# Completion waits among Pool instructions and between the two TensorE row halves in a hand-synchronised group-norm and 7x7 convolution kernel

A Trainium2 kernel in raw Bass, reviewed for correctness before it was run.

## The reference

~~~python
import numpy as np
import jax
import jax.numpy as jnp
def _softmax(x, axis=-1):
    return jax.nn.softmax(x, axis=axis)
def _gelu(x):
    return jax.nn.gelu(x, approximate=True)
def _silu(x):
    return jax.nn.silu(x)
def _sigmoid(x):
    return jax.nn.sigmoid(x)
def _layernorm(x, axis=-1, eps=1e-05):
    m = jnp.mean(x, axis=axis, keepdims=True)
    v = jnp.var(x, axis=axis, keepdims=True)
    return (x - m) / jnp.sqrt(v + eps)
def _scatter_add(tgt, idx, src, axis=0):
    return tgt.at[idx].add(src)
def _segment_sum(src, seg, n):
    return jax.ops.segment_sum(src, seg, n)
kernel_name = 'mk_conv_preact_d1_conv_nchw128_r4_14a504'
def setup_inputs(seed: int=0):
    np.random.seed(seed)
    _w = jnp.asarray
    def _rec_inputs():
        import jax
        import jax.numpy as jnp
        _gk = jax.random.key(seed)
        x = -0.0003957 + 1 * jax.random.normal(jax.random.fold_in(_gk, 1), (32, 32, 56, 56), jnp.float32)
        return x
    x = _rec_inputs()
    def _L0_conv_setup():
        import jax, jax.numpy as jnp
        import numpy as np
        DILATED_KS = (7, 7)
        SCALING = 1.0
        GROUPS = 1
        STRIDE = (1, 1)
        PADDING = (3, 3)
        def construct_kernel(weight, P):
            Hk, Wk = DILATED_KS
            lim_h, lim_w = (Hk // 2, Wk // 2)
            O, Cg, K = weight.shape
            ph = jnp.clip(P[0] * SCALING, -lim_h, lim_h) + lim_h
            pw = jnp.clip(P[1] * SCALING, -lim_w, lim_w) + lim_w
            ih = jnp.floor(ph).astype(jnp.int32)
            iw = jnp.floor(pw).astype(jnp.int32)
            rh = ph - ih
            rw = pw - iw
            cidx = jnp.broadcast_to(jnp.arange(Cg)[:, None], (Cg, K))
            kern = jnp.zeros((O, Cg, Hk, Wk), dtype=weight.dtype)
            corners = [(0, 0, (1 - rh) * (1 - rw)), (0, 1, (1 - rh) * rw), (1, 0, rh * (1 - rw)), (1, 1, rh * rw)]
            for di, dj, frac in corners:
                kern = kern.at[:, cidx, ih + di, iw + dj].add(weight * frac[None], mode='drop')
            return kern
        key = jax.random.key(seed)
        k1, k2, k3, k4 = jax.random.split(key, 4)
        x = jax.random.normal(k1, (32, 32, 56, 56), dtype=jnp.float32)
        weight = jax.random.normal(k2, (32, 32, 9), dtype=jnp.float32) * 0.05
        P = jax.random.normal(k3, (2, 32, 9), dtype=jnp.float32)
        bias = jax.random.normal(k4, (32,), dtype=jnp.float32) * 0.05
        return {'x': x, 'weight': weight, 'P': P, 'bias': bias}
    _L0_conv_all = _L0_conv_setup()
    _L0_conv_in = {k: v for k, v in _L0_conv_all.items() if k in ('weight', 'P', 'bias')}
    del _L0_conv_all
    return {'x': x, 'L0_conv_weight': _L0_conv_in['weight'], 'L0_conv_P': _L0_conv_in['P'], 'L0_conv_bias': _L0_conv_in['bias']}
def reference(x, L0_conv_weight, L0_conv_P, L0_conv_bias):
    import jax
    import jax.numpy as jnp
    def _L0_conv_ref(x, weight, P, bias):
        import jax, jax.numpy as jnp
        import numpy as np
        DILATED_KS = (7, 7)
        SCALING = 1.0
        GROUPS = 1
        STRIDE = (1, 1)
        PADDING = (3, 3)
        def construct_kernel(weight, P):
            Hk, Wk = DILATED_KS
            lim_h, lim_w = (Hk // 2, Wk // 2)
            O, Cg, K = weight.shape
            ph = jnp.clip(P[0] * SCALING, -lim_h, lim_h) + lim_h
            pw = jnp.clip(P[1] * SCALING, -lim_w, lim_w) + lim_w
            ih = jnp.floor(ph).astype(jnp.int32)
            iw = jnp.floor(pw).astype(jnp.int32)
            rh = ph - ih
            rw = pw - iw
            cidx = jnp.broadcast_to(jnp.arange(Cg)[:, None], (Cg, K))
            kern = jnp.zeros((O, Cg, Hk, Wk), dtype=weight.dtype)
            corners = [(0, 0, (1 - rh) * (1 - rw)), (0, 1, (1 - rh) * rw), (1, 0, rh * (1 - rw)), (1, 1, rh * rw)]
            for di, dj, frac in corners:
                kern = kern.at[:, cidx, ih + di, iw + dj].add(weight * frac[None], mode='drop')
            return kern
        kern = construct_kernel(weight, P)
        out = jax.lax.conv_general_dilated(x, kern, window_strides=STRIDE, padding=[(PADDING[0], PADDING[0]), (PADDING[1], PADDING[1])], dimension_numbers=('NCHW', 'OIHW', 'NCHW'), feature_group_count=GROUPS)
        return out + bias[None, :, None, None]
    def _gn(v, G=32, eps=1e-05):
        B_, C_, H_, W_ = v.shape
        g = v.reshape(B_, G, C_ // G, H_, W_)
        m = jnp.mean(g, axis=(2, 3, 4), keepdims=True)
        s = jnp.var(g, axis=(2, 3, 4), keepdims=True)
        return ((g - m) / jnp.sqrt(s + eps)).reshape(v.shape)
    def _ln_c(v, eps=1e-06):
        m = jnp.mean(v, axis=1, keepdims=True)
        s = jnp.var(v, axis=1, keepdims=True)
        return (v - m) / jnp.sqrt(s + eps)
    def _ln_t(v, eps=1e-05):
        m = jnp.mean(v, axis=-1, keepdims=True)
        s = jnp.var(v, axis=-1, keepdims=True)
        return (v - m) / jnp.sqrt(s + eps)
    def _to_tokens(v):
        B_, C_, H_, W_ = v.shape
        return v.reshape(B_, C_, H_ * W_).transpose(0, 2, 1)
    def _from_tokens(t, like):
        B_, C_, H_, W_ = like.shape
        return t.transpose(0, 2, 1).reshape(B_, C_, H_, W_)
    x = x + _L0_conv_ref(_gn(x), L0_conv_weight, L0_conv_P, L0_conv_bias)
    return x
_drawn_inputs = setup_inputs
def setup_inputs(seed=0):
    import zlib
    import numpy as np
    out = dict(_drawn_inputs(seed))
    spreads = {}
    factors = {}
    for name, (base, spread) in spreads.items():
        noise = np.random.default_rng([zlib.crc32(name.encode()), seed]).standard_normal(out[name].shape)
        drawn = base * np.exp(spread * noise) if base else spread * noise
        out[name] = jnp.asarray(drawn.astype(out[name].dtype))
    for name, factor in factors.items():
        out[name] = (out[name] * factor).astype(out[name].dtype)
    return out
~~~

## The kernel before

This version failed with a data race:

~~~text
RaceCondition: Serialization hazard (Pool instruction with Q7 core 6 writing SBUF partitions 96-111 then Pool instruction with Q7 core 0 writing SBUF partitions 96-111): the earlier instruction is Pool instruction #37 and engine Pool is only synchronized with Pool instructions through #31 when the current instruction issues; two Q7 cores both reading, or both writing, the same 16 SBUF partitions at the same time can corrupt data and hang the Pool engine (seen on trn2 hardware). Make the Pool engine wait for the earlier instruction's completion before it issues the current one.
Earlier instruction:
I-1995 :  PL Memset out=[dt.float16@xs_set+9090:[[17280, 128], [480, 18], [1, 30]]] mode=Const constant=0  update:S[edges_zeroed]++1
Current instruction:
I-1998 :  PL TensorScalarPtr wait:S[newton]>=6 out=[dt.float32@xn_set+368641:[[3840, 32], [960, 2], [32, 14], [1, 28]]] in=[dt.float32@xraw_set+602112:[[6272, 32], [1, 2], [2, 392]], dt.float32@scale_set+192:[[2, 32], [1, 1]], dt.float32@offset_set+192:[[2, 32], [1, 1]]] op0=AluOpType.mult reverse0=False op1=AluOpType.add reverse1=False apply_transpose=False is_tensor_scalar_addr=False is_scalar_tensor_tensor=False is_tensor_tensor_scan=False negate_second_output=False  update:S[last_group_normalised]++1
~~~

~~~python
import concourse.bass as bass
from concourse import mybir
from contextlib import ExitStack
BATCH, CH, SIDE = 32, 32, 56
TAPS = 7
POINTS = 9
GROUPS = 4
ROWS = SIDE // GROUPS
PER = 2
UNITS = BATCH // PER
PLANE = ROWS * SIDE
PAD = TAPS // 2
WPAD = 64
QW = SIDE // 4
QS = QW + 1
N = PER * ROWS * QW
SLOTS = ROWS + 1
XLINES = PER * SLOTS
HALF = 64
X_SCALE = 256.0
W_SCALE = 2048.0
EPS = 1e-5
RING = 4
WINDOW = (0, 1, 2, 3)
LAG = 14
STREAMS = [(1, 1), (1, 0), (1, 2), (0, 1), (0, 0), (0, 2), (2, 1), (2, 0), (2, 2)]
NS = len(STREAMS)
BATCHES = [(0, 1), (1, 2), (3, 1), (4, 2), (6, 1), (7, 2)]
DIFFS = 4
NORMS = 2
OUTS = 7
NEWTON = 6
DMA = 16
LOAD = PER * GROUPS * DMA
CHUNKS = 3
CP = CH * CHUNKS
def build(nc, x, weight, P, bias, out):
    fp32 = mybir.dt.float32
    fp16 = mybir.dt.float16
    i32 = mybir.dt.int32
    ALU = mybir.AluOpType
    ACT = mybir.ActivationFunctionType
    AX = mybir.AxisListType
    ctx = ExitStack()
    with ctx:
        def sb(name, shape, dt):
            return ctx.enter_context(nc.sbuf_tensor(name, shape, dt))
        def ps(name, shape):
            return ctx.enter_context(nc.psum_tensor(name, shape, fp32))
        def sem(name):
            return ctx.enter_context(nc.semaphore(name))
        xraw = sb("xraw", [128, RING * PER, PLANE], fp32)
        photo = sb("photo", [128, 2, PER, PLANE], fp32)
        junk = sb("junk", [128, 2, PER, PLANE], fp16)
        moments = sb("moments", [128, 2 * PER], fp32)
        ssq = moments[:, 0:PER]
        xsum = moments[:, PER:2 * PER]
        negmean = sb("negmean", [128, PER], fp32)
        var = sb("var", [128, PER], fp32)
        std = sb("std", [128, PER], fp32)
        rinv = sb("rinv", [128, PER], fp32)
        rtmp = sb("rtmp", [128, PER], fp32)
        scale = sb("scale", [128, PER], fp32)
        offset = sb("offset", [128, PER], fp32)
        xn = sb("xn", [128, 2, 2, XLINES, WPAD // 2], fp32)
        d = sb("d", [128, 2, XLINES, WPAD // 2], fp32)
        e = sb("e", [128, 3, 2, XLINES, QS], fp32)
        xs = sb("xs", [128, 2, NS, 2, SLOTS + 1, QS, PER], fp16)
        m11 = sb("m11", [128, N], fp32)
        eo = sb("eo", [128, N, 2], fp32)
        part = sb("part", [128, 2, N, 2], fp32)
        result = sb("result", [128, 2, PER * PLANE], fp32)
        wnat = sb("wnat", [CH, CH * POINTS], fp32)
        pts = sb("pts", [CP, 2, CHUNKS], fp32)
        offs = sb("offs", [CP, 24], fp32)
        hat = sb("hat", [CP, CHUNKS, 24], fp32)
        ident = sb("ident", [CH, CH], fp32)
        eye = sb("eye", [128, 128], fp32)
        fold = sb("fold", [128, 128], fp32)
        own = sb("own", [CP, CH], fp32)
        diag = sb("diag", [CP, CHUNKS, 16, CH], fp32)
        cols = sb("cols", [CP, CHUNKS, 8, CH], fp32)
        kern = sb("kern", [128, 4, 2, 2, HALF], fp32)
        sums4 = sb("sums4", [128, 5, 2, 2, HALF], fp32)
        w = sb("w", [128, 2, NS, 2, 2, HALF], fp16)
        wx = sb("wx", [128, 2, NS, 2, 2, HALF], fp16)
        wmax = sb("wmax", [CH, 1], fp32)
        srow = sb("srow", [1, 5], fp32)
        scales = sb("scales", [128, 3], fp32)
        biascol = sb("biascol", [128, 1], fp32)
        ones = sb("ones", [1, 128], fp32)
        unused = sb("unused", [1, 1], fp32)
        zeros = sb("zeros", [128, 512], fp16)
        ps_eo = ps("ps_eo", [128, 2, 512])
        ps_x = ps("ps_x", [128, 2, 512])
        ps_y = ps("ps_y", [128, 2, 512])
        ps_s = ps("ps_s", [128, 512])
        ps_stat = ps("ps_stat", [128, 512])
        var_ps = ps_stat[:, 0:PER]
        mean_ps = ps_stat[:, PER:2 * PER]
        x_loaded = [sem(f"x_loaded_{r}") for r in range(RING)]
        stored = [sem("stored_even"), sem("stored_odd")]
        weights_loaded = sem("weights_loaded")
        points_loaded = sem("points_loaded")
        bias_loaded = sem("bias_loaded")
        photo_loaded = [sem("photo_loaded_even"), sem("photo_loaded_odd")]
        filters_exchanged = sem("filters_exchanged")
        sum_ready = sem("sum_ready")
        negmean_ready = sem("negmean_ready")
        ssq_ready = sem("ssq_ready")
        folded = sem("folded")
        var_ready = sem("var_ready")
        std_ready = sem("std_ready")
        newton = sem("newton")
        normalised = sem("normalised")
        last_group_normalised = sem("last_group_normalised")
        differenced = sem("differenced")
        hi_ready = sem("hi_ready")
        lo_ready = sem("lo_ready")
        conv_done = sem("conv_done")
        m11_ready = sem("m11_ready")
        seeded = sem("seeded")
        combined = sem("combined")
        eye_built = sem("eye_built")
        own_built = sem("own_built")
        fold_built = sem("fold_built")
        offs_built = sem("offs_built")
        ones_built = sem("ones_built")
        ident_built = sem("ident_built")
        zeros_built = sem("zeros_built")
        xn_zeroed = sem("xn_zeroed")
        edges_zeroed = sem("edges_zeroed")
        hats = sem("hats")
        diag_ready = sem("diag_ready")
        cols_ready = sem("cols_ready")
        weights_turned = sem("weights_turned")
        wmax_ready = sem("wmax_ready")
        wmax_row = sem("wmax_row")
        srow_step = sem("srow_step")
        scales_in_psum = sem("scales_in_psum")
        scales_ready = sem("scales_ready")
        kern_in_psum = sem("kern_in_psum")
        kern_ready = sem("kern_ready")
        filt_summed = sem("filt_summed")
        whi_ready = sem("whi_ready")
        wlo_ready = sem("wlo_ready")
        marked = sem("marked")
        block = ctx.enter_context(nc.Block())
        def image(r, m):
            return xraw[:, r * PER + m, :]
        def dram_rows(t, u, m, g):
            return t[bass.ds(u * PER + m, 1), :, GROUPS - 1 - g::GROUPS, :].rearrange("m c n w -> (m c) n w")
        def fetch(queue, u, r, m, g):
            queue.dma_start(image(r, m)[32 * g:32 * g + 32, :].rearrange("c (n w) -> c n w", w=SIDE),
                            dram_rows(x, u, m, (2 - g) % GROUPS)).then_inc(x_loaded[r], DMA)
        def mean_fold(u):
            return (1, 3)[u] if isinstance(u, int) and u < 2 else u + 2
        def var_fold(u):
            return 2 if isinstance(u, int) and u == 0 else u + 3
        def put(queue, u, par, m, g):
            queue.dma_start(dram_rows(out, u, m, g),
                            result[32 * g:32 * g + 32, par, PLANE * m:PLANE * (m + 1)].rearrange(
                                "c (n w) -> c n w", w=SIDE)).then_inc(stored[par], DMA)
        def last_store(queue, first):
            queue.wait_ge(combined, OUTS * UNITS)
            for m in range(PER):
                for g in (first, first + 2):
                    put(queue, UNITS - 1, (UNITS - 1) % 2, m, g)
        def width(s):
            return QS - 1 if STREAMS[s] in ((1, 1), (1, 2), (2, 1), (2, 2)) else QS
        def stream(s, par, count):
            i, j = STREAMS[s]
            if j != 1:
                return e[:, i].rearrange("p s (m n) q -> p s m (n q)", m=PER)
            src = xn[:, par, 0] if i == 1 else d[:, i // 2]
            return src[:, :, 1:2 * width(s):2].rearrange("p (m n) q -> p m n q", m=PER)
        def halves(par, n, s, count):
            if count == 1:
                return xs[:, par, s, n, 0:SLOTS, 0:width(s)].rearrange("p n q m -> p m n q")
            return xs[:, par, s:s + count, n, 0:SLOTS].rearrange("p s n q m -> p s m (n q)")
        def both(ap, step):
            return bass.AP(tensor=ap.tensor, offset=ap.offset, ap=[ap.ap[0], [step, 2], *ap.ap[1:]])
        def bank(s):
            if s in (0, 3, 6):
                return ps_s[:, 0:N]
            return {1: ps_eo, 4: ps_x, 7: ps_y}[s - (s % 3 == 2)][:, (s % 3) - 1, 0:N]
        def pair_of(t):
            return t[:, :, 0:N].rearrange("p k n -> p n k")
        def two_phases(flat, k):
            return flat.rearrange("p (n k) -> p n k", k=4)[:, :, k::2]
        SUMS = [((1, 2), 0, 1), ((3, 4), 3, 3)]
        PURE = [(0, 4), (1, 7)]
        def filters(n):
            if n == 0:
                return sums4[:, 4:5], slice(0, 1)
            if n == 1:
                return sums4[:, 0:2], slice(1, 3)
            if n == 2:
                return kern[:, 0::2], slice(4, 6)
            if n == 3:
                return sums4[:, 2:4], slice(3, 7, 3)
            return kern[:, 1::2], slice(7, 9)
        FILTER_STEPS = 5
        FILTER_OF = (1, 2, 2, 4, 3, 3, 4, 5, 5)
        def flat(ap):
            return ap.rearrange("p s a b c -> p s (a b c)")
        @block.sync
        def _(sp):
            def load(u, r, groups=range(GROUPS)):
                for m in range(PER):
                    for g in groups:
                        fetch(sp, u, r, m, g)
            def store(u, par):
                sp.wait_ge(combined, OUTS * u + OUTS)
                for m in range(PER):
                    for g in range(GROUPS):
                        put(sp, u, par, m, g)
            load(0, 0, (0, 1))
            load(1, 1)
            sp.dma_start(biascol[:, :], bias.rearrange("(a c b) -> a c b", a=1, b=1)
                         .broadcast_to([GROUPS, CH, 1])).then_inc(bias_loaded, DMA)
            load(2, 2)
            load(3, 3)
            sp.wait_ge(wlo_ready, FILTER_STEPS)
            for a in (0, HALF):
                sp.dma_start(wx[a:a + HALF].rearrange("p n s a b c -> p (n s a b c)"),
                             w[HALF - a:2 * HALF - a].rearrange("p n s a b c -> p (n s a b c)")
                             ).then_inc(filters_exchanged, DMA)
            with sp.Fori(0, UNITS // RING - 1) as it:
                for h in range(RING):
                    u = it * RING + h
                    sp.wait_ge(normalised, NORMS * u + NORMS)
                    sp.wait_ge(last_group_normalised, NORMS * u + NORMS)
                    load(u + RING, h)
                    store(u, h % 2)
            for u in range(UNITS - RING, UNITS - 1):
                store(u, u % 2)
            last_store(sp, 0)
            for par in range(2):
                sp.wait_ge(stored[par], LOAD * (UNITS // 2))
        @block.scalar
        def _(act):
            for m in range(PER):
                for g in (2, 3):
                    fetch(act, 0, 0, m, g)
            act.wait_ge(ones_built, 1)
            act.activation(unused[:, :], ones[:, 0:1], ACT.Sqrt)
            def sums(u, r, nth):
                act.wait_ge(x_loaded[r], LOAD * (nth + 1))
                if not isinstance(u, int) or u > 0:
                    act.wait_ge(folded, mean_fold(u - 1))
                for m in range(PER):
                    last = act.activation(junk[:, r % 2, m, :], image(r, m), ACT.Identity, accum_out=xsum[:, m:m + 1])
                last.then_inc(sum_ready, 1)
            def squares(u, r):
                act.wait_ge(negmean_ready, u + 1)
                if not isinstance(u, int) or u > 0:
                    act.wait_ge(folded, var_fold(u - 1))
                for m in range(PER):
                    last = act.activation(junk[:, r % 2, m, :], image(r, m), ACT.Square, bias=negmean[:, m:m + 1],
                                          accum_out=ssq[:, m:m + 1])
                last.then_inc(ssq_ready, 1)
            def root(u):
                act.wait_ge(var_ready, u + 1)
                act.activation(std[:, :], var[:, :], ACT.Sqrt).then_inc(std_ready, 1)
            def normalise(u, r, first=False):
                act.wait_ge(newton, NEWTON * (u + 1))
                if not first:
                    act.wait_ge(differenced, DIFFS * (u - 1))
                    act.wait_ge(hi_ready, NS * (u - 1))
                    act.wait_ge(lo_ready, NS * (u - 1))
                for m in range(PER):
                    act.activation(xn[0:96, r % 2, :, SLOTS * m + 1:SLOTS * m + 1 + ROWS, 1:1 + SIDE // 2],
                                   image(r, m)[0:96, :].rearrange("p (n w k) -> p k n w", n=ROWS, k=2),
                                   ACT.Identity, bias=offset[0:96, m:m + 1],
                                   scale=scale[0:96, m:m + 1]).then_inc(normalised, 1)
            def high(u, par, s, count, first=False):
                if s == 0:
                    act.wait_ge(normalised, NORMS * (u + 1))
                    act.wait_ge(last_group_normalised, NORMS * (u + 1))
                else:
                    act.wait_ge(differenced, DIFFS * u + {1: 1, 3: 2, 4: 3, 6: 2, 7: 4}[s])
                if not first:
                    act.wait_ge(conv_done, NS * (u - 2) + s + count)
                act.activation(halves(par, 0, s, count), stream(s, par, count), ACT.Copy).then_inc(hi_ready, count)
            def middle(u, first=False):
                act.wait_ge(conv_done, NS * u + 1)
                if not first:
                    act.wait_ge(combined, OUTS * (u - 1) + 1)
                act.activation(m11[:, :], bank(0), ACT.Identity, bias=biascol[:, 0:1],
                               scale=scales[:, 1:2]).then_inc(m11_ready, 1)
            def seed(u, par, k, nth, first=False):
                if first:
                    act.wait_ge(marked, k + 1)
                else:
                    act.wait_ge(combined, OUTS * (u - 1) + (4, 7)[k])
                act.wait_ge(photo_loaded[par], LOAD * (nth + 1))
                act.activation(pair_of((ps_x, ps_y)[k]).rearrange("p (n m) k -> p m n k", m=PER),
                               photo[:, par].rearrange("p m (n k) -> p m n k", k=4)[:, :, :, k::2],
                               ACT.Copy, scale=scales[:, 2:3]).then_inc(seeded, 1)
            def step(u, h, nth, half, nxt, stats, early, first=False):
                a = 1 - h % 2
                if nxt:
                    high(u + 1, a, *BATCHES[0], first=first)
                if stats:
                    squares(u + 2, (h + 2) % RING)
                if nxt:
                    high(u + 1, a, *BATCHES[1], first=first)
                middle(u, first)
                seed(u, h % 2, 0, half, first)
                if early:
                    sums(u + 3, (h + 3) % RING, nth)
                if nxt:
                    for batch in BATCHES[2:]:
                        high(u + 1, a, *batch, first=first)
                seed(u, h % 2, 1, half, first)
                if stats:
                    root(u + 2)
                    normalise(u + 2, (h + 2) % RING)
            sums(0, 0, 0)
            squares(0, 0)
            root(0)
            act.wait_ge(xn_zeroed, 6)
            normalise(0, 0, first=True)
            def filter_high(n):
                act.wait_ge(filt_summed, (3, 1, 0, 2, 0)[n])
                act.wait_ge(kern_ready, 2)
                src, dst = filters(n)
                act.activation(flat(w[:, 0, dst]), flat(src), ACT.Copy).then_inc(whi_ready, 1)
            act.wait_ge(edges_zeroed, 6)
            high(0, 0, *BATCHES[0], first=True)
            filter_high(0)
            filter_high(1)
            high(0, 0, *BATCHES[1], first=True)
            sums(1, 1, 0)
            filter_high(2)
            filter_high(3)
            filter_high(4)
            for batch in BATCHES[2:]:
                high(0, 0, *batch, first=True)
            squares(1, 1)
            sums(2, 2, 0)
            root(1)
            normalise(1, 1, first=True)
            act.wait_ge(bias_loaded, DMA)
            for h in range(RING):
                step(h, h, (h + 3) // RING, h // 2, True, True, True, first=h == 0)
            with act.Fori(1, UNITS // RING - 1) as it:
                for h in range(RING):
                    step(it * RING + h, h, it + (h + 3) // RING, it * 2 + h // 2, True, True, True)
            for h in range(RING):
                u = UNITS - RING + h
                step(u, h, (u + 3) // RING, u // 2, u + 1 < UNITS, u + 2 < UNITS, u + 3 < UNITS)
            last_store(act, 1)
        @block.vector
        def _(dve):
            def mean(u):
                dve.wait_ge(folded, mean_fold(u))
                dve.wait_ge(newton, NEWTON * u)
                dve.tensor_copy(negmean[:, :], mean_ps).then_inc(negmean_ready, 1)
            def spread(u):
                dve.wait_ge(folded, var_fold(u))
                dve.tensor_scalar(var[:, :], var_ps, -1.0, EPS, ALU.mult, ALU.add).then_inc(var_ready, 1)
            def rstd(u, first=False):
                dve.wait_ge(std_ready, u + 1)
                k = NEWTON * u
                dve.reciprocal(rinv[:, :], std[:, :]).then_inc(newton, 1)
                dve.wait_ge(newton, k + 1)
                dve.tensor_tensor(rtmp[:, :], rinv[:, :], rinv[:, :], ALU.mult).then_inc(newton, 1)
                dve.wait_ge(newton, k + 2)
                dve.tensor_tensor(rtmp[:, :], rtmp[:, :], var[:, :], ALU.mult).then_inc(newton, 1)
                dve.wait_ge(newton, k + 3)
                dve.tensor_scalar(rtmp[:, :], rtmp[:, :], -0.5 * X_SCALE, 1.5 * X_SCALE,
                                  ALU.mult, ALU.add).then_inc(newton, 1)
                dve.wait_ge(newton, k + 4)
                if not first:
                    dve.wait_ge(normalised, NORMS * u)
                    dve.wait_ge(last_group_normalised, NORMS * u)
                dve.tensor_tensor(scale[:, :], rtmp[:, :], rinv[:, :], ALU.mult).then_inc(newton, 1)
                dve.wait_ge(newton, k + 5)
                dve.tensor_tensor(offset[:, :], scale[:, :], negmean[:, :], ALU.mult).then_inc(newton, 1)
            def less(o, x0, shift, x1):
                dve.tensor_tensor(o, both(x0, shift), both(x1, 0), ALU.subtract).then_inc(differenced, 1)
            def odd_differences(u, par):
                dve.wait_ge(normalised, NORMS * (u + 1))
                dve.wait_ge(last_group_normalised, NORMS * (u + 1))
                less(e[:, 1], xn[:, par, 0, :, 0:2 * QS:2], 2, xn[:, par, 0, :, 1:2 * QS:2])
            def differences(u, par):
                half = 2 * QS + 1
                dve.wait_ge(normalised, NORMS * (u + 1))
                dve.wait_ge(last_group_normalised, NORMS * (u + 1))
                even = xn[:, par, 1, :, 0:half]
                before = bass.AP(tensor=even.tensor, offset=even.offset - 1, ap=even.ap)
                less(d[:, :, :, 0:half], before, 1, xn[:, par, 0, :, 0:half])
            def second_differences(u, i):
                dve.wait_ge(differenced, DIFFS * u + 2)
                less(e[:, i], d[:, i // 2, :, 0:2 * QS:2], 2, d[:, i // 2, :, 1:2 * QS:2])
            def low(u, par, s, count):
                dve.wait_ge(hi_ready, NS * u + s + count)
                dve.tensor_tensor(halves(par, 1, s, count), stream(s, par, count), halves(par, 0, s, count),
                                  ALU.subtract).then_inc(lo_ready, count)
            def add(o, psum, x):
                dve.scalar_tensor_tensor(o, psum, scales[:, 1:2], x, ALU.mult, ALU.add).then_inc(combined, 1)
            def twice(ap):
                return ap.unsqueeze(2).broadcast_to([128, N, 2])
            def outs_0(u):
                dve.wait_ge(conv_done, NS * u + 3)
                dve.wait_ge(m11_ready, u + 1)
                add(eo[:, :, :], pair_of(ps_eo), twice(m11[:, :]))
            def outs_1(u):
                dve.wait_ge(conv_done, NS * u + 4)
                dve.wait_ge(combined, OUTS * u + 1)
                add(part[:, 0], twice(bank(3)), eo[:, :, :])
            def outs_2(u, par, nth):
                dve.wait_ge(conv_done, NS * u + 6)
                dve.wait_ge(combined, OUTS * u + 2)
                dve.wait_ge(stored[par], LOAD * nth)
                for m in range(PER):
                    add(two_phases(result[:, par, PLANE * m:PLANE * (m + 1)], 0), pair_of(ps_x)[:, m::PER],
                        part[:, 0, m::PER])
            def outs_3(u):
                dve.wait_ge(conv_done, NS * u + 7)
                dve.wait_ge(combined, OUTS * u + 1)
                add(part[:, 1], twice(bank(6)), eo[:, :, :])
            def outs_4(u, par):
                dve.wait_ge(conv_done, NS * u + 9)
                dve.wait_ge(combined, OUTS * u + 5)
                for m in range(PER):
                    add(two_phases(result[:, par, PLANE * m:PLANE * (m + 1)], 1), pair_of(ps_y)[:, m::PER],
                        part[:, 1, m::PER])
            def step(u, h, nth, nxt, stats, early):
                a = 1 - h
                if nxt:
                    odd_differences(u + 1, a)
                    differences(u + 1, a)
                    low(u + 1, a, *BATCHES[0])
                    low(u + 1, a, *BATCHES[1])
                    second_differences(u + 1, 0)
                    second_differences(u + 1, 2)
                outs_0(u)
                if nxt:
                    low(u + 1, a, *BATCHES[2])
                outs_1(u)
                if stats:
                    spread(u + 2)
                if nxt:
                    low(u + 1, a, *BATCHES[3])
                if stats:
                    rstd(u + 2)
                if early:
                    mean(u + 3)
                if nxt:
                    low(u + 1, a, *BATCHES[4])
                outs_2(u, h, nth)
                if nxt:
                    low(u + 1, a, *BATCHES[5])
                outs_3(u)
                outs_4(u, h)
            dve.memset(zeros[:, :], 0.0).then_inc(zeros_built, 1)
            for n in range(16):
                g, r, t = n % 4, n // 4 % 2, n // 8
                dve.memset(offs[:, n:n + 1], -float(4 * t + WINDOW[g] - 1 + r)).then_inc(offs_built, 1)
            dve.memset(ones[:, :], 1.0).then_inc(ones_built, 1)
            dve.memset(xn[:, :, :, :, 0:1], 0.0).then_inc(xn_zeroed, 1)
            dve.memset(xn[:, :, :, :, 1 + SIDE // 2:WPAD // 2], 0.0).then_inc(xn_zeroed, 1)
            for par in range(2):
                dve.memset(xn[:, par, :, ::SLOTS, 1:1 + SIDE // 2], 0.0).then_inc(xn_zeroed, 1)
                dve.memset(xn[96:128, par, :, ROWS::SLOTS, 1:1 + SIDE // 2], 0.0).then_inc(xn_zeroed, 1)
            dve.wait_ge(points_loaded, 2 * DMA)
            dve.tensor_scalar(pts[:, :, :], pts[:, :, :], -float(PAD), float(PAD), ALU.max, ALU.min).then_inc(hats, 1)
            dve.wait_ge(hats, 1)
            dve.wait_ge(offs_built, 16 + 8)
            for a, b, t in ((0, 16, 0), (16, 24, 1)):
                dve.scalar_tensor_tensor(hat[:, :, a:b], pts[:, t, :].unsqueeze(2).broadcast_to([CP, CHUNKS, b - a]),
                                         float(PAD), offs[:, a:b].unsqueeze(1).broadcast_to([CP, CHUNKS, b - a]),
                                         ALU.add, ALU.add).then_inc(hats, 1)
            dve.wait_ge(hats, 3)
            dve.scalar_tensor_tensor(hat[:, :, :], hat[:, :, :], -1.0, hat[:, :, :], ALU.mult, ALU.min
                                     ).then_inc(hats, 1)
            dve.wait_ge(hats, 4)
            dve.tensor_scalar(hat[:, :, :], hat[:, :, :], 1.0, 0.0, ALU.add, ALU.max).then_inc(hats, 1)
            dve.wait_ge(weights_loaded, DMA)
            dve.tensor_reduce(wmax[:, :], wnat[:, :], AX.X, ALU.max, apply_absolute_value=True
                              ).then_inc(wmax_ready, 1)
            dve.wait_ge(hats, 5)
            dve.wait_ge(own_built, 1 + CHUNKS)
            dve.wait_ge(weights_turned, 1)
            for k in range(CHUNKS):
                dve.tensor_tensor(diag[:, k], hat[:, k, 0:16].unsqueeze(2).broadcast_to([CP, 16, CH]),
                                  own[:, :].unsqueeze(1).broadcast_to([CP, 16, CH]), ALU.mult
                                  ).then_inc(diag_ready, 1)
                dve.tensor_tensor(cols[:, k], ps_s[0:CP, CH * k:CH * k + CH].unsqueeze(1).broadcast_to([CP, 8, CH]),
                                  hat[:, k, 16:24].unsqueeze(2).broadcast_to([CP, 8, CH]), ALU.mult
                                  ).then_inc(cols_ready, 1)
            mean(0)
            dve.wait_ge(wmax_row, 1)
            dve.tensor_reduce(srow[:, 0:1], ps_stat[0:1, 8:8 + CH], AX.X, ALU.max).then_inc(srow_step, 1)
            dve.wait_ge(srow_step, 1)
            dve.tensor_scalar(srow[:, 1:2], srow[:, 0:1], 2.0 ** -60, None, ALU.max).then_inc(srow_step, 1)
            dve.wait_ge(srow_step, 2)
            dve.tensor_scalar(srow[:, 0:1].bitcast(i32), srow[:, 1:2].bitcast(i32), 0x7F800000, None,
                              ALU.bitwise_and).then_inc(srow_step, 1)
            dve.wait_ge(srow_step, 3)
            dve.reciprocal(srow[:, 1:2], srow[:, 0:1]).then_inc(srow_step, 1)
            dve.wait_ge(srow_step, 4)
            dve.tensor_scalar(srow[:, 2:3], srow[:, 1:2], W_SCALE, None, ALU.mult).then_inc(srow_step, 1)
            dve.tensor_scalar(srow[:, 3:4], srow[:, 0:1], 1.0 / (W_SCALE * X_SCALE), None,
                              ALU.mult).then_inc(srow_step, 1)
            dve.tensor_scalar(srow[:, 4:5], srow[:, 1:2], W_SCALE * X_SCALE, None, ALU.mult).then_inc(srow_step, 1)
            dve.wait_ge(scales_in_psum, 1)
            dve.tensor_copy(scales[:, :], ps_s[:, 128:131]).then_inc(scales_ready, 1)
            dve.wait_ge(scales_ready, 1)
            spread(0)
            rstd(0, first=True)
            for t, pair in enumerate((ps_eo, ps_x)):
                dve.wait_ge(kern_in_psum, 2 * t + 2)
                dve.tensor_scalar(kern[:, :, :, t, :].rearrange("p j q (r o) -> p r (j q) o", r=2),
                                  pair[:, :, 0:256].rearrange("p r (v o) -> p r v o", o=CH),
                                  scales[:, 0:1], None, ALU.mult).then_inc(kern_ready, 1)
            def filter_sum(n, o, a, b):
                dve.tensor_tensor(flat(o), flat(a), flat(b), ALU.add).then_inc(filt_summed, 1)
            def filter_low(n):
                dve.wait_ge(whi_ready, n + 1)
                src, dst = filters(n)
                dve.tensor_tensor(flat(w[:, 1, dst]), flat(src), flat(w[:, 0, dst]), ALU.subtract
                                  ).then_inc(wlo_ready, 1)
            dve.wait_ge(kern_ready, 2)
            filter_sum(0, sums4[:, 0:2], kern[:, 0::2], kern[:, 1::2])
            filter_sum(1, sums4[:, 2:4], kern[:, 0:2], kern[:, 2:4])
            dve.wait_ge(filt_summed, 1)
            filter_sum(2, sums4[:, 4:5], sums4[:, 0:1], sums4[:, 1:2])
            odd_differences(0, 0)
            differences(0, 0)
            low(0, 0, *BATCHES[0])
            filter_low(0)
            low(0, 0, *BATCHES[1])
            filter_low(1)
            second_differences(0, 0)
            second_differences(0, 2)
            mean(1)
            for batch in BATCHES[2:4]:
                low(0, 0, *batch)
            for n in (2, 3, 4):
                filter_low(n)
            for batch in BATCHES[4:]:
                low(0, 0, *batch)
            spread(1)
            rstd(1)
            mean(2)
            for u in range(2):
                step(u, u, 0, True, True, True)
            with dve.Fori(1, UNITS // 2 - 2) as it:
                for h in range(2):
                    step(it * 2 + h, h, it, True, True, True)
            for h in range(4):
                u = UNITS - 4 + h
                step(u, u % 2, u // 2, u + 1 < UNITS, u + 2 < UNITS, u + 3 < UNITS)
        @block.gpsimd
        def _(pool):
            for t in range(2):
                pool.dma_start(pts[:, t, :], P[t:t + 1].rearrange("t c (a k) -> (t c a) k", a=CHUNKS)
                               ).then_inc(points_loaded, DMA)
            pool.dma_start(wnat[:, :], weight.rearrange("o c k -> o (c k)")).then_inc(weights_loaded, DMA)
            pool.memset(ident[:, :], 0.0).then_inc(ident_built, 1)
            pool.wait_ge(ident_built, 1)
            pool.affine_select(out=ident[:, :], in_=ident[:, :], compare_op=ALU.not_equal, fill=1.0,
                               base=0, pattern=[[-1, CH]], channel_multiplier=1).then_inc(ident_built, 1)
            for n in range(8):
                j, q = n // 2, n % 2
                pool.memset(offs[:, 16 + n:17 + n], -float(4 * q + j)).then_inc(offs_built, 1)
            pool.memset(own[:, :], 0.0).then_inc(own_built, 1)
            for n in range(CHUNKS):
                pool.wait_ge(own_built, n + 1)
                pool.affine_select(out=own[:, :], in_=own[:, :], compare_op=ALU.not_equal, fill=1.0,
                                   base=-n, pattern=[[-CHUNKS, CH]], channel_multiplier=1).then_inc(own_built, 1)
            pool.memset(eye[:, :], 0.0).then_inc(eye_built, 1)
            for n, k in enumerate(range(1 - GROUPS, GROUPS)):
                pool.wait_ge(eye_built, n + 1)
                pool.affine_select(out=eye[:, :], in_=eye[:, :], compare_op=ALU.not_equal, fill=1.0,
                                   base=32 * k, pattern=[[-1, 128]], channel_multiplier=1).then_inc(eye_built, 1)
            pool.wait_ge(eye_built, 2 * GROUPS)
            pool.tensor_scalar(fold[:, :], eye[:, :], -1.0 / (SIDE * SIDE), None, ALU.mult).then_inc(fold_built, 1)
            for par in range(2):
                for s in (0, 6):
                    pool.memset(xs[:, par, s, :, 0:SLOTS, QS - 1, :], 0.0).then_inc(edges_zeroed, 1)
                pool.memset(xs[:, par, :, :, SLOTS].rearrange("p s a q m -> p (s a) (q m)"), 0.0
                            ).then_inc(edges_zeroed, 1)
            def normalise(u):
                pool.wait_ge(newton, NEWTON * (u + 1))
                if u > 1:
                    pool.wait_ge(differenced, DIFFS * (u - 1))
                    pool.wait_ge(hi_ready, NS * (u - 1))
                    pool.wait_ge(lo_ready, NS * (u - 1))
                for m in range(PER):
                    pool.tensor_scalar(xn[96:128, u % 2, :, SLOTS * m:SLOTS * m + ROWS, 1:1 + SIDE // 2],
                                       image(u % RING, m)[96:128, :].rearrange("p (n w k) -> p k n w", n=ROWS, k=2),
                                       scale[96:128, m:m + 1], offset[96:128, m:m + 1], ALU.mult, ALU.add
                                       ).then_inc(last_group_normalised, 1)
            def image_again(u):
                if u > 1:
                    pool.wait_ge(seeded, 2 * (u - 1))
                for m in range(PER):
                    for g in range(GROUPS):
                        pool.dma_start(photo[32 * g:32 * g + 32, u % 2, m, :].rearrange("c (n w) -> c n w", w=SIDE),
                                       dram_rows(x, u, m, g)).then_inc(photo_loaded[u % 2], DMA)
            pool.wait_ge(xn_zeroed, 6)
            normalise(0)
            image_again(0)
            normalise(1)
            image_again(1)
            for u in range(2, UNITS):
                normalise(u)
                image_again(u)
        @block.tensor
        def _(pe):
            pe.wait_ge(zeros_built, 1)
            for n in range(8):
                last = pe.matmul(ps_y[:, n % 2, 0:N], zeros[:, 0:128], zeros[:, 0:N], start=True, stop=True)
            last.then_inc(marked, 1)
            pe.wait_ge(weights_loaded, DMA)
            pe.wait_ge(ident_built, 2)
            by_point = wnat[:, :].rearrange("o (p k) -> o k p", k=CHUNKS)
            for k in range(CHUNKS):
                last = pe.matmul(ps_s[0:CP, CH * k:CH * k + CH], by_point[:, k], ident[:, :], start=True, stop=True)
            last.then_inc(weights_turned, 1)
            pe.wait_ge(wmax_ready, 1)
            pe.matmul(ps_stat[0:1, 8:8 + CH], wmax[:, :], ident[:, :], start=True, stop=True).then_inc(wmax_row, 1)
            def fold_columns(a, b):
                for p in (0, HALF):
                    last = pe.matmul(ps_stat[p:p + HALF, a:b], fold[:, p:p + HALF], moments[:, a:b],
                                     start=True, stop=True)
                last.then_inc(folded, 1)
            def mean(u):
                pe.wait_ge(sum_ready, u + 1)
                pe.wait_ge(negmean_ready, u)
                fold_columns(PER, 2 * PER)
            def variance(u):
                pe.wait_ge(ssq_ready, u + 1)
                fold_columns(0, PER)
            def both_moments(u, mean_too=True):
                pe.wait_ge(ssq_ready, u + 1)
                pe.wait_ge(var_ready, u)
                if mean_too:
                    pe.wait_ge(sum_ready, u + 2)
                    pe.wait_ge(negmean_ready, u + 1)
                fold_columns(0, 2 * PER if mean_too else PER)
            pe.wait_ge(ones_built, 1)
            for k in range(CHUNKS):
                pe.wait_ge(diag_ready, k + 1)
                pe.wait_ge(cols_ready, k + 1)
                if k == CHUNKS - 1:
                    pe.wait_ge(fold_built, 1)
                    pe.wait_ge(wmax_ready, 1)
                    mean(0)
                for n in range(4):
                    last = pe.matmul((ps_eo, ps_x)[n // 2][:, n % 2, 0:256],
                                     diag[:, k, 4 * n:4 * n + 4, :].rearrange("p g c -> p (g c)"),
                                     cols[:, k].rearrange("p v o -> p (v o)"), start=k == 0, stop=k == CHUNKS - 1)
                    if k == CHUNKS - 1:
                        last.then_inc(kern_in_psum, 1)
            pe.wait_ge(srow_step, 7)
            pe.matmul(ps_s[:, 128:131], ones[:, :], srow[:, 2:5], start=True, stop=True).then_inc(scales_in_psum, 1)
            variance(0)
            pe.wait_ge(kern_ready, 2)
            pe.wait_ge(scales_ready, 1)
            for k in range(2):
                last = pe.matmul(ps_x[:, k, 0:N], zeros[:, 0:128], zeros[:, 0:N], start=True, stop=True)
            last.then_inc(marked, 1)
            mean(1)
            both_moments(1)
            def fold_part(p0, a, b):
                for p in (0, HALF):
                    last = pe.matmul(ps_stat[p:p + HALF, a:b], fold[p0:p0 + HALF, p:p + HALF],
                                     moments[p0:p0 + HALF, a:b], start=p0 == 0, stop=p0 != 0)
                if p0:
                    last.then_inc(folded, 1)
            PRODUCTS = [(s, n, q, t) for s in range(NS) for n in range(3) for q in range(2 if s < NS - 1 else 1)
                        for t in range(2)]
            FIRST = [[p[0] for p in PRODUCTS].index(s) for s in range(NS)]
            LAST = [f - 1 for f in FIRST[1:]] + [len(PRODUCTS) - 1]
            def product(p0, par, c):
                s, n, q, t = PRODUCTS[c]
                into = bank(s).rearrange("p (n q) -> p n q", n=ROWS)
                wide = min(QW, width(s) - q)
                for p, filt, slot in ((HALF, w, t), (0, wx, t + (p0 == 0))):
                    last = pe.matmul(into[p:p + HALF, :, 0:PER * wide], filt[p0:p0 + HALF, n // 2, s, q, t, :],
                                     xs[p0:p0 + HALF, par, s, n % 2, slot:slot + ROWS, q:q + wide, :].rearrange(
                                         "p n q m -> p n (q m)"),
                                     start=p0 == 0 and c == FIRST[s] and s not in (4, 5, 7, 8),
                                     stop=p0 != 0 and c == LAST[s], skip_group_check=True)
                if p0 and c == LAST[s]:
                    last.then_inc(conv_done, 1)
            def step(u, par, stats, early, first=False):
                for c, (s, n, q, t) in enumerate(PRODUCTS):
                    if c == FIRST[s]:
                        if s == 0 and not first:
                            pe.wait_ge(combined, OUTS * (u - 1) + 5)
                        if s == 3:
                            pe.wait_ge(m11_ready, u + 1)
                        if s == 4:
                            if stats:
                                pe.wait_ge(ssq_ready, u + 3)
                                pe.wait_ge(var_ready, u + 2)
                                if early:
                                    pe.wait_ge(sum_ready, u + 4)
                                    pe.wait_ge(negmean_ready, u + 3)
                                pe.nop(nofuse=True)
                                fold_part(0, 0, 2 * PER if early else PER)
                            pe.wait_ge(seeded, 2 * u + 1)
                        if s == 6:
                            pe.wait_ge(combined, OUTS * u + 2)
                        if s == 7:
                            pe.wait_ge(seeded, 2 * u + 2)
                        pe.wait_ge(lo_ready, NS * u + s + 1)
                        pe.nop(nofuse=True)
                    if stats and c == FIRST[4] + 3:
                        fold_part(HALF, 0, 2 * PER if early else PER)
                    product(0, par, c)
                    if c >= LAG:
                        product(HALF, par, c - LAG)
                    elif not first:
                        product(HALF, 1 - par, c - LAG + len(PRODUCTS))
            pe.wait_ge(filters_exchanged, 2 * DMA)
            for u in range(2):
                step(u, u, True, True, first=u == 0)
            with pe.Fori(1, UNITS // 2 - 2) as it:
                for h in range(2):
                    step(it * 2 + h, h, True, True)
            for h in range(4):
                u = UNITS - 4 + h
                step(u, u % 2, u + 2 < UNITS, u + 3 < UNITS)
            for c in range(len(PRODUCTS) - LAG, len(PRODUCTS)):
                product(HALF, (UNITS - 1) % 2, c)
def kernel(**inputs):
    import numpy as np
    import concourse.bacc as bacc
    from concourse.bass_utils import run_bass_kernel_spmd
    nc = bacc.Bacc("TRN2", target_bir_lowering=False, num_devices=1)
    arrays, args = {}, []
    for name in ("x", "L0_conv_weight", "L0_conv_P", "L0_conv_bias"):
        a = np.ascontiguousarray(inputs[name])
        arrays[name] = a
        args.append(nc.dram_tensor(name, a.shape, mybir.dt.from_np(a.dtype), kind="ExternalInput").ap())
    args.append(nc.dram_tensor("out", (BATCH, CH, SIDE, SIDE), mybir.dt.float32, kind="ExternalOutput").ap())
    build(nc, *args)
    r = run_bass_kernel_spmd(nc, [arrays], core_ids=[0])
    return r.results[0]["out"]
~~~

## The change

The kernel group-normalises each image and runs the 7x7 convolution as nine filtered streams. TensorE takes each stream's contraction in two 64-row halves, the second trailing the first by 14 products. This version makes GpSimd wait for its edge memsets before it normalises partitions 96 to 127. It also counts the first half's completions in `upper_done` and `upper_folded`, so that the second half enters a PSUM bank only after the first half has left it.

~~~diff
--- before.py
+++ after.py
@@ -128,8 +128,10 @@
         ones_built = sem("ones_built")
         ident_built = sem("ident_built")
         zeros_built = sem("zeros_built")
         xn_zeroed = sem("xn_zeroed")
+        upper_done = sem("upper_done")
+        upper_folded = sem("upper_folded")
         edges_zeroed = sem("edges_zeroed")
         hats = sem("hats")
         diag_ready = sem("diag_ready")
         cols_ready = sem("cols_ready")
@@ -603,8 +605,9 @@
                     for g in range(GROUPS):
                         pool.dma_start(photo[32 * g:32 * g + 32, u % 2, m, :].rearrange("c (n w) -> c n w", w=SIDE),
                                        dram_rows(x, u, m, g)).then_inc(photo_loaded[u % 2], DMA)
             pool.wait_ge(xn_zeroed, 6)
+            pool.wait_ge(edges_zeroed, 6)
             normalise(0)
             image_again(0)
             normalise(1)
             image_again(1)
@@ -671,10 +674,9 @@
             def fold_part(p0, a, b):
                 for p in (0, HALF):
                     last = pe.matmul(ps_stat[p:p + HALF, a:b], fold[p0:p0 + HALF, p:p + HALF],
                                      moments[p0:p0 + HALF, a:b], start=p0 == 0, stop=p0 != 0)
-                if p0:
-                    last.then_inc(folded, 1)
+                last.then_inc(folded if p0 else upper_folded, 1)
             PRODUCTS = [(s, n, q, t) for s in range(NS) for n in range(3) for q in range(2 if s < NS - 1 else 1)
                         for t in range(2)]
             FIRST = [[p[0] for p in PRODUCTS].index(s) for s in range(NS)]
             LAST = [f - 1 for f in FIRST[1:]] + [len(PRODUCTS) - 1]
@@ -687,10 +689,15 @@
                                      xs[p0:p0 + HALF, par, s, n % 2, slot:slot + ROWS, q:q + wide, :].rearrange(
                                          "p n q m -> p n (q m)"),
                                      start=p0 == 0 and c == FIRST[s] and s not in (4, 5, 7, 8),
                                      stop=p0 != 0 and c == LAST[s], skip_group_check=True)
-                if p0 and c == LAST[s]:
-                    last.then_inc(conv_done, 1)
+                if c == LAST[s]:
+                    last.then_inc(conv_done if p0 else upper_done, 1)
+            def lower(u, par, c):
+                if c in FIRST:
+                    pe.wait_ge(upper_done, NS * u + FIRST.index(c) + 1)
+                    pe.nop(nofuse=True)
+                product(HALF, par, c)
             def step(u, par, stats, early, first=False):
                 for c, (s, n, q, t) in enumerate(PRODUCTS):
                     if c == FIRST[s]:
                         if s == 0 and not first:
@@ -713,14 +720,16 @@
                             pe.wait_ge(seeded, 2 * u + 2)
                         pe.wait_ge(lo_ready, NS * u + s + 1)
                         pe.nop(nofuse=True)
                     if stats and c == FIRST[4] + 3:
+                        pe.wait_ge(upper_folded, u + 1)
+                        pe.nop(nofuse=True)
                         fold_part(HALF, 0, 2 * PER if early else PER)
                     product(0, par, c)
                     if c >= LAG:
-                        product(HALF, par, c - LAG)
+                        lower(u, par, c - LAG)
                     elif not first:
-                        product(HALF, 1 - par, c - LAG + len(PRODUCTS))
+                        lower(u - 1, 1 - par, c - LAG + len(PRODUCTS))
             pe.wait_ge(filters_exchanged, 2 * DMA)
             for u in range(2):
                 step(u, u, True, True, first=u == 0)
             with pe.Fori(1, UNITS // 2 - 2) as it:
@@ -729,9 +738,9 @@
             for h in range(4):
                 u = UNITS - 4 + h
                 step(u, u % 2, u + 2 < UNITS, u + 3 < UNITS)
             for c in range(len(PRODUCTS) - LAG, len(PRODUCTS)):
-                product(HALF, (UNITS - 1) % 2, c)
+                lower(UNITS - 1, (UNITS - 1) % 2, c)
 def kernel(**inputs):
     import numpy as np
     import concourse.bacc as bacc
     from concourse.bass_utils import run_bass_kernel_spmd
~~~

## The check

The check is the build for the chip, then a run in the instruction-level simulator with its race detector on. The run must end, and the outputs must be finite and agree with the reference within bounds. The ways it can end:

A. it passes
B. a data race: two accesses to the same memory (SBUF, PSUM or DRAM) that nothing orders, a PSUM bank conflict among them
C. a semaphore race: a wait that different increments can meet, or an increment or clear that is not ordered with a wait and can change what the wait sees
D. deadlock or hang: instructions wait on each other for ever, whether the build finds the cycle, the simulator stops, or the run times out
E. NaN or inf turns up in an output or on the way
F. wrong values: finite, but they differ from the reference by more than the check allows
G. a read of memory that was never written or still holds another tile's data, or an access out of bounds
H. the build refuses the kernel: no space, an operand or instruction that the hardware rules do not allow, or a check of the builder such as low-precision accumulation
I. the chip stops the program with an error

## The review, before the run

**Pool order (the earlier failure).** The edge memsets cover 128 partitions, while `normalise` starts at partition 96 and is served by core 0 there.
- `edges_zeroed` receives 2 × (2 + 1) = 6 increments, all from Pool. `pool.wait_ge(edges_zeroed, 6)` is therefore met only when every memset has completed.
- The report already had Pool synchronised through #31. The wait extends that through #37, the last memset.
- After that point Pool issues only `normalise` and DMAs. Every `normalise` uses the same partitions, hence the same cores.

**Row halves in one bank.** The Trainium skill's PSUM page says that TensorE writes from different row tiles of one tiling mode into one bank and quadrant at the same time collide.
- Streams 0 to 7 have 12 products each and stream 8 has 6, 102 in all.
- The upper half of s ends at `FIRST[s]+11`, or +5 for stream 8, and the lower half starts at `FIRST[s]+14`. The awaited increment is always issued before the wait.
- For s=8 the lower start falls at c=8 of the next step. It waits for 9(u-1)+9 = 9u, reached at c=101 of the step before.
- The drain loop waits for at most 9·15+9 = 144, which is the total.
- While lower s runs, the uppers belong to s+1 and s+2, in other banks. Across the step boundary, lower 7 and 8 (`ps_y`) meet upper 0 and 1 (`ps_s`, `ps_eo`).

**Lower half, then the next upper half in the same bank.**
- `ps_s`: 0→3 through `m11_ready`, 3→6 through `combined` 7u+2, and 6→0 through `combined` 7(u-1)+5.
- `ps_eo`: the same wait at s=0 covers `outs_0`.
- `ps_x` and `ps_y`: `seeded`, behind `combined` +4 and +7.

**Statistics bank.** `upper_folded` rises once per step with `stats`, so `u + 1` is exact for u = 0..13. The next `fold_part(0, …)` waits for `var_ready` u+2, which is behind `folded` u+4, the previous step's lower fold. At u=13 the missing `negmean_ready` wait is covered by `ssq_ready` 16, since `squares(15)` waits for it.

**Semaphores.** `upper_done` and `upper_folded` are incremented and awaited on PE alone, and each increment sits on a matmul. Splitting `then_inc` leaves `conv_done` at 9 per unit and `folded` at one per fold. `photo_loaded`, `x_loaded` and `stored` never have two units in flight on one count.

**Deadlock.** PE reaches c=61 for `outs_1`. That needs `sums(u+3)`, which sits behind `middle(u)` (c=25) and `seed(u, 0)`. `rstd(u+2)` needs ACT's `root`, whose `high` batches need `conv_done` 9u, met at c=13 of step u. No cycle found, and the new waits look only backwards on PE.

**Buffers.**
- `xn` and `xs` parity reuse is guarded by `differenced`, `hi_ready`, `lo_ready` and `conv_done`. `conv_done` follows the upper half.
- `e` and `d` are single, but the last `low(u)` has seen `hi_ready` 9u+9 before they are overwritten.
- `photo` waits for `seeded` 2(u-1); `result` waits for `stored`; `moments` waits for `folded`.

**Doubtful place.** `seed(0, k=0)` writes `ps_x` but, besides its photo, waits only for `marked` 1, the `ps_y` zeroing. `middle(0)` has already waited for `conv_done` 1, which lies after the `ps_x` zeroing on PE, so it is ordered.

**Written bits.** The zero matmuls set columns 0..391 of `ps_x` and `ps_y`, and streams 4, 5, 7 and 8 never use `start`. The seeds therefore accumulate. Other banks start at a full-width q=0 product.

**Build and numerics.** Two more semaphores, existing builder calls and arithmetic on `u` already used elsewhere. The arithmetic is unchanged, and normalised data scaled by 256 stays inside fp16.

Least trust goes to the steady state: the earlier run stopped before the first `step`, so a second ordering rule could still bite there, on PE or Pool.

A 0.81, B 0.10, C 0.02, D 0.03, E 0.005, F 0.015, G 0.005, H 0.01, I 0.005.

Forecast: A

## The result

The version passed the check. It also gave the right result on a Trainium2 chip.

## Why

**Pool memsets, then `normalise`.** The earlier run decides this place. Its report names a memset at `xs_set+9090`. One parity of `xs` takes 9 × 2 × 16 × 15 × 2 = 8640 elements, and 9090 − 8640 = 450 = 15 × 30. So this is slot 15 of parity 1, the last of the six edge memsets. The current instruction writes `xn_set+368641` = 96 × 3840 + 1, which is `normalise(0)` with m = 0.

In the memset, core 6 serves partitions 96-111. In the instruction that starts at partition 96, core 0 serves them. The Trainium skill's page "GPSIMD Engine Reference" says that program order does not hold one core back for another.

The new `pool.wait_ge(edges_zeroed, 6)` asks for all 2 × (2 + 1) increments, and each is attached to a memset. A wait for 5 would have left exactly the reported memset open (not run). After it, Pool's only compute is `normalise`, always on partitions 96 to 127, so the cores keep one mapping.

**Upper and lower row halves in one bank.** `product(0, …)` and `product(HALF, …)` read different rows and write the same bank. The upper half of stream s ends at `FIRST[s]+11`, or +5 for stream 8. The lower half begins at `FIRST[s]+14`. At that point `pe.wait_ge(upper_done, NS * u + FIRST.index(c) + 1)` asks for the completion of the last upper matmul, because the increment sits on that matmul.

While the lower half of a stream runs, upper products go to other banks. Streams that return to a bank wait on readers: `m11_ready` before stream 3, `combined` before streams 6 and 0, and `seeded`, raised only after the readers of the previous unit, before streams 4 and 7.

**The self-wait cannot block.** PE both raises and awaits `upper_done`, so each increment must be issued before its wait. At the step boundary, c = 8 handles product 96, the first of stream 8 of the previous unit. `lower(u - 1, …)` asks for 9(u−1) + 9 = 9u, issued at c = 101 of the step before.

Passing `u` there would ask for 9u + 9. The waiter would stand at c = 8 and the increment at c = 101 of the same step, so PE would wait for ever (not run).

**Statistics bank.** `upper_folded` rises once in each step with `stats`, u = 0 to 13, and the wait is `u + 1`. In `fold_part`, `folded` still rises only for the lower half, so `mean_fold` and `var_fold` keep their values. Had both halves raised `folded`, `spread` and `mean` could have read sums over 64 of the 128 rows (not run).

**Seeds.** Streams 4, 5, 7 and 8 never set `start`. They add to ACT's seed because the zero matmuls earlier left the written bits set on those columns. Besides its photo, `seed(0, k=0)` waits only for `marked` 1, but `middle(0)` has already waited for `conv_done` 1, which follows the zeroing of `ps_x` on PE.

**What is not settled.** The change holds two repairs, and the earlier run stopped at the first place. No run shows this version without `upper_done` and `upper_folded`, so whether the check would have refused it is open. Whether each `pe.nop(nofuse=True)` is needed is not shown either.

## On a chip

This version also gave the right result on a Trainium2 chip. A simulator pass alone would leave open how the two row halves meet in real time: the Trainium skill's page "PSUM — Partial Sum Buffer" reports that colliding row tiles raise an error at 4 or more columns and give silently wrong sums at 1 or 2, the widths that the statistics fold uses being 4 and 2. One good chip run does not cover every timing, and for that nothing further is shown.

## The review in hindsight

The forecast was right. The deciding steps were the two counts. First came the six `edges_zeroed` increments against the wait for 6, which closes exactly the pair in the earlier report.

The second was the placing of each `upper_done` increment before its wait in PE's order, including the wrap: "For s=8 the lower start falls at c=8 of the next step. It waits for 9(u-1)+9 = 9u, reached at c=101 of the step before." That ruled out a failure the change could have brought, a PE that waits for itself.

One line is thinner than the rest: "`photo_loaded`, `x_loaded` and `stored` never have two units in flight on one count" is stated without its waits. The code bears it out: `pool.wait_ge(seeded, 2 * (u - 1))` for the photo, the `normalised` and `last_group_normalised` waits before `load(u + RING, h)`, and `dve.wait_ge(stored[par], LOAD * nth)`.

The remaining doubt about the steady state was fair, since the earlier run stopped before it.

## What to carry to other kernels

When a Pool instruction starts at another partition than an earlier one not yet waited for, check which core serves each partition in both, and if they differ where both instructions read, or both write, put a wait for the completion of the earlier one or an explicit drain between them. When two row halves of TensorE add into one PSUM bank and quadrant, check that a wait or an explicit drain puts the second behind the completion of the last matmul of the first. When an engine waits on its own increments, check that each increment is issued before its wait, above all where work wraps into the next trip.
